# A change to a kernel

A Trainium2 kernel in raw Bass. Each change is traced through the code before it is run; then its result is given, and at the end why.

## The inputs

From the reference program:

~~~python
kernel_name = 'mk_xattn_ffn_d1_seqx_r8_828e6c'
~~~

The reference program's inputs, by name, type and shape:

~~~text
x: float32 [64, 128, 128]
ctx_768: float32 [64, 77, 96]
L0_xattn_q_w: float32 [128, 128]
L0_xattn_q_b: float32 [128]
L0_xattn_kv_w: float32 [96, 256]
L0_xattn_kv_b: float32 [256]
L0_xattn_proj_w: float32 [128, 128]
L0_xattn_proj_b: float32 [128]
L0_ffn_gamma: float32 [128]
L0_ffn_beta: float32 [128]
L0_ffn_router_w: float32 [8, 128]
L0_ffn_W1: float32 [8, 128, 512]
L0_ffn_W2: float32 [8, 512, 128]
~~~

## The kernel

This version passes the check below. Parts that the changes do not touch are left out, as marked.

~~~python
from contextlib import ExitStack
import concourse.bass as bass
from concourse import mybir
F = mybir.dt.float32
R = mybir.dt.float32r
U32 = mybir.dt.uint32
ALU = mybir.AluOpType
ACT = mybir.ActivationFunctionType
AX = mybir.AxisListType
NB, S, D = 64, 128, 128
CS, CD = 77, 96
H, HD = 16, 8
E, FF = 8, 512
BLK = 512
NBLK = (2 * NB * S + E * (BLK - 1)) // BLK
AREA = NB * S + BLK
K1 = 18
NYO = 8
ROW = 144
NC = NB // 4
TC = 4 * S
KC = 4 * CS
SCALE = float(HD) ** -0.5
# ... lines 24 to 30 stand in the diff
    def __getitem__(self, name):
        if name not in self.made:
            self.made[name] = self.ctx.enter_context(self.nc.semaphore("s_" + name))
        return self.made[name]
class Waiter:
    def __init__(self, eng, sems):
        self.eng, self.sems, self.met = eng, sems, {}
    def wait_ge(self, name, value):
        if value > self.met.get(name, 0):
            self.met[name] = value
            self.eng.wait_ge(self.sems[name], value)
def stage_order():
    at = lambda c, *names: [(n, c) for n in names] if 0 <= c < NC else []
    gap = lambda n: [None] * n
    def front(c0, i):
        c, n = c0 + 1, c0 + 2
        if i == 0:
            return at(c, "CT", "CH", "CL", "XT", "XP")
        if i == 1:
            return at(c, "KP", "QP", "KH") + at(n, "LX") + at(c, "KL", "QH", "QL") + [None]
        if i == 2:
            two = [("KG", c, 0), ("KG", c, 1), ("KG", c, 2), ("KG", c, 3), ("QG", c, 0), ("QG", c, 1)]
            return (two if 0 <= c < NC else []) + at(n, "A0", "A1", "A2") + (at(n, "WP") if n == 0 else [])
        two = [("QG", c, 2), ("QG", c, 3)]
# ... lines 55 to 64 stand in the diff
            out += [("SW", c, j)] + gap(5 if c < NC - 4 else 2)
        return out
    def table(k):
        return ([("TA", k, j) for j in range(13)] + gap(8) + [("TM", k), ("TE", k)] + [("TA", k, j) for j in range(13, 18) if k == 1])
    def counted(c):
        i = COUNTED.index(c)
        return ([("PD",)] if c == NC - 1 else []) + [("TN", i, j) for j in range(3)] + {NC - 4: table(1), NC - 1: table(2)}.get(c, [])
# ... lines 72 to 74 left out
    def put(step):
        if step:
            out.append(step)
            if step[:1] == ("TP",) and step[2] == 16:
                if blocks:
                    scatters.extend(("SW", step[1], j) for j in range(8))
                else:
                    tails[2] += gap(3) + rows(step[1])
            if step[:1] == ("TP",) and step[2] == 13 and step[1] in COUNTED:
# ... lines 84 to 88 left out
    for t in range(-8, NB + 4):
        c0, i = divmod(t, 4)
        if i == 1 and 0 <= c0 - 2 < NC:
            tails[0] += norms(c0 - 2)
        if i == 1 and 0 <= c0 - 3 < NC:
            tails[1] += router(c0 - 3)
        if t >= 4 and t % 6 == 4 and t // 6 < E:
            put(("WL", t // 6))
        if t >= 5 and t % 6 in (5, 0) and (t - 5) // 6 < E:
            put(("WS", (t - 5) // 6, 0 if t % 6 == 5 else 1))
        near = front(c0, i)
        steps = []
        if t % 2 == 1 and ok(t + 1):
            put(("KD", (t + 1) // 2))
# ... lines 103 to 109 stand in the diff
                steps.append((name, b, int(s[2:])) if s[2:] else (name, b))
        n = max(len(steps), 1)
        fed = 0
        for k in range(n):
            if k < len(steps):
# ... lines 115 to 121 left out
    tails[1] += gap(max(len(tails[0]) - len(tails[1]), 0) + 3) + router(NC - 2)
    tails[0] += norms(NC - 1)
    tails[1] += gap(max(len(tails[0]) - len(tails[1]), 0) + 5) + router(NC - 1)
# ... lines 125 to 128 left out
    for step in expert_steps():
        put(step)
        if step[0] in ("M1", "M2"):
# ... lines 132 to 135 left out
        if step[0] == "M1":
            late = step[1] >= (10 if step[2] == 3 else NBLK - 3)
# ... lines 138 to 142 left out
        if step[0] == "YT" and step[1] == NBLK - 1:
# ... lines 144 to 147 left out
BANKED = ("XT", "QP", "CT", "KP", "QG", "KG", "VP", "MT", "OT", "ON", "PR", "ZT", "RT", "LT", "RK", "TM")
def bank_uses(order):
# ... lines 150 to 153 left out
            k = 2 if late else n % 3
            uses[step] = (k, taken[k])
            taken[k] += 1
            n += 1
# ... lines 158 to 163 stand in the diff
    rest = list(range(NC))
    loaded = 0
    for k in range(4 * NBLK + LAG + 4):
        u, f = divmod(k, 4)
        if u < NBLK:
            out.append(("M1", u, f))
            if f == 3 and u + 3 < NBLK:
                out.append(("BW1", u + 3))
        if f == (3 if u < NBLK - 6 else 0) and 0 <= u - 2 < NBLK:
            out.append(("YT", u - 2))
        if f == 1 and u + 1 < NBLK:
            out.append(("BT", u + 1))
        k2 = k - LAG
        if 0 <= k2 < 4 * NBLK:
            u2, f2 = divmod(k2, 4)
            out.append(("M2", u2, f2))
            if f2 == 3:
                out.append(("YC", u2))
                if u2 + 3 < NBLK:
                    out.append(("BW2", u2 + 3))
        if f == 1 and u >= 2 and rest:
            out.append(("RL", rest.pop(0)))
        if f == 2 and u + 3 < NBLK:
            out.append(("BX", u + 3))
        if f == 0 and FIRST_SUM <= u < NBLK:
# ... lines 189 to 192 left out
            out.append(("YL", loaded))
            loaded += 1
    for c in range(loaded, NC + 2):
        if c < NC:
            out.append(("YL", c))
# ... lines 198 to 201 left out
def xattn_moe(nc, x, ctx_in, qw, qb, kw, kb, vw, vb, pw, pb, gam, bet, rwT, W1, W2, ident, sel, one24, iota, cst, tok, spare, out):
    st = ExitStack()
    with st:
        sems = Sems(nc, st)
# ... lines 206 to 208 left out
        xs = nc.dram_tensor("xs", (E * AREA + (E - 1) * BLK, ROW), F, kind="Internal").ap()
# ... lines 210 to 213 left out
        tri = tile(st, "tri", [128, 128])
        ones = tile(st, "ones", [128, 128])
        tri16 = tile(st, "tri16", [128, 16, 16])
        places = tile(st, "places", [128, 9])
        p512, eoff = places[:, 0:1], places[:, 1:9]
        eo2 = tile(st, "eo2", [128, 33])
        tokf = tile(st, "tokf", [128, 4], F, 2)
        dst = tile(st, "dst", [128, 4, 8])
        ws = tile(st, "ws", [128, 4, 512], R)
        idf = tile(st, "idf", [128, 128])
        selr = tile(st, "selr", [128, 16, 128], R)
        rwh, rwl = tile(st, "rw", [128, 128], R, 2)
        cols = tile(st, "cols", [128, 8])
        iot = tile(st, "iot", [128, 4, 8])
# ... lines 228 to 250 left out
        tsum = tile(st, "tsum", [128, 8], F, 2)
# ... lines 252 to 293 left out
        qd = tile(sa, "qd", [128, 2, 4, 4, S], R, 2)
        kd = tile(sa, "kd", [128, 2, 4, 4, CS], R, 2)
# ... lines 296 to 307 left out
        tris = tri16, tile(sb, "tri32", [128, 32, 32])
        cum = cum1, tris[1]
        xnb = tile(sb, "xnb", [128, TC], F, 2)
        gh, gl = tile(sb, "gh", [128, TC], R, 2), tile(sb, "gl", [128, TC], R, 2)
        sf = tile(sb, "sf", [128, TC], F, 3)
        sh = tile(sb, "sh", [128, TC], R, 6)
        sl = tile(sb, "sl", [128, TC], R, 6)
        w1 = [ws[:, 0:2, :]] + [t[:, :, :] for t in tile(sb, "w1o", [128, 2, 512], R, 2)]
        w2 = [ws[:, 2:4, :]] + [t[:, :, :] for t in tile(sb, "w2o", [128, 2, 512], R, 2)]
        yT = tile(sb, "yT", [128, TC], F, 2)
        yo = tile(sb, "yo", [128, 4, 128], F, NYO)
        w8 = tile(sb, "w8", [128, 4, 2, 8], F)
        w4 = tile(sb, "w4", [128, 4, 2], F, NYO + 4)
        to = tile(sb, "to", [128, 4], U32, NYO + 4)
        rr = tile(sb, "rr", [128, NC, TC])
        y0, y1 = tile(sb, "y0", [128, TC], F, 4), tile(sb, "y1", [128, TC], F, 4)
        sb.close()
        pt = lambda name, n: [st.enter_context(nc.psum_tensor(f"{name}{i}", [128, 512], F)) for i in range(n)]
        pm, ps, pT, po = pt("pm", 3), pt("ps", 2), pt("pt", 2), pt("po", 1)[0]
        order = stage_order()
        scored, layered, n, m = {}, {}, 0, 0
        for step in order:
            n += step[0] == "SC"
            m += step[0] == "M1"
            scored[step], layered[step] = n, m
        uses, taken_a = bank_uses(order)
# ... lines 334 to 339 stand in the diff
        rows_res = res.rearrange("b n d -> (b n) d")
        def bank(*step):
            s, n = uses[step]
            return pm[s], f"pm{s}", n
        def freed(*step):
            s, n = uses[step]
            return f"pm{s}", n + 1
        qc_done = lambda c, g: freed("QG", c, g)
        kc_done = lambda c, g: freed("KG", c, g)
        block = st.enter_context(nc.Block())
        @block.sync
        def _(eng):
            w = Waiter(eng, sems)
            def load(dst, src, name):
                eng.dma_start(dst, src).then_inc(sems[name], 16)
            def x_load(c):
                load(xin[c % 4][:, :, :], x[4 * c:4 * c + 4].rearrange("b n d -> n b d"), f"lx{c % 4}")
            def c_load(c):
                load(cin[c % 3][:, :, :], ctx_in[4 * c:4 * c + 4].rearrange("b m d -> m b d"), f"lc{c % 3}")
# ... lines 359 to 382 stand in the diff
                    load(kd[s][32 * j:32 * j + 24, :, :, j, :].rearrange("p i g m -> p (i g) m").bitcast(F),
                         kc[c % 2][32 * j:32 * j + 24, i:i + 2, :, :].rearrange("p i g m -> p (i g) m").bitcast(F), f"kd{s}")
            def QD(p):
# ... lines 386 to 392 stand in the diff
                    load(qd[s][32 * j:32 * j + 24, :, :, j, :].rearrange("p i g m -> p (i g) m").bitcast(F),
                         qc[c % 2][32 * j:32 * j + 24, i:i + 2, :, :].rearrange("p i g m -> p (i g) m").bitcast(F), f"qd{s}")
            def XS(c):
                w.wait_ge("xr", 4 * c + 4)
                load(res[4 * c:4 * c + 4].rearrange("b n d -> n b d"), xr[c % 2][:, :, :], f"sx{c % 2}")
            def WL(e_):
                s = e_ % 2
                w.wait_ge("wlo", 2 * (e_ - 1))
                load(wr[s][:, 0, :], W1[e_], f"wr{s}")
                load(wr[s][:, 1, :].rearrange("p (k d) -> p k d", k=4), W2v[e_], f"wr{s}")
            def WS(e_, k):
                if k:
                    w.wait_ge("wlo", 2 * e_ + 2)
                    load(wsd[e_].rearrange("a p w -> p a w"), ws[:, :, :].bitcast(F), "wst")
            def many(src, lo, hi, top):
                return list(nc.values_load_multi_w_load_instructions(src[0:1, lo:hi], engines=[mybir.EngineType.SP], min_val=0,
                                                                     max_val=top)[1])
            def PD():
                w.wait_ge("padi", 1)
                for at in many(padi, 0, E, E * AREA - BLK):
                    load(xs[bass.ds(at, BLK), :].rearrange("(p q) w -> p (q w)", p=128),
                         spare[0:BLK, :].rearrange("(p q) w -> p (q w)", p=128), "pads")
            at_row, at_exp = {}, {}
            def BX(u):
                if u not in at_row:
                    w.wait_ge("tab", 1 if u < K1 else 2)
                    top = min(u + 4, K1 if u < K1 else NBLK)
                    at_row.update(zip(range(u, top), many(offi, u, top, E * AREA + (E - 2) * BLK)))
                    at_exp.update(zip(range(u, top), many(ebi, u, top, E - 1)))
# ... lines 422 to 428 stand in the diff
                w.wait_ge("bT", u - 2)
                w.wait_ge("w8", u - 2)
                load(flat(xb[u % 3]), xs[bass.ds(at_row[u], BLK), :].rearrange("(p q) w -> p (q w)", p=128), f"xb{u % 3}")
            def BW1(u):
                w.wait_ge("wst", 16 * E)
                w.wait_ge("wlo", 2 * E)
                w.wait_ge("M1", 4 * (u - 2))
                if u == 1:
                    w.wait_ge(*freed("PR", NB - 1))
                load(w1[u % 3].bitcast(F), wsd[bass.ds(at_exp[u], 1), 0:2].rearrange("e a p w -> p (e a) w"), f"w1{u % 3}")
            def BW2(u):
                w.wait_ge("M2", 4 * (u - 2))
                load(w2[u % 3].bitcast(F), wsd[bass.ds(at_exp[u], 1), 2:4].rearrange("e a p w -> p (e a) w"), f"w2{u % 3}")
            def RL(c):
                w.wait_ge(*freed("PR", NB - 1))
                w.wait_ge(f"sx{c % 2}", 16 * (c // 2 + 1))
                load(rr[:, c, :], lines(rows_res, c), "rr")
            def YL(c):
                k = c % 4
                w.wait_ge(f"so{k}", 16 * (c // 4))
                last = K1 + 7 if c < 8 else K1 + 12 if c < 12 else K1 + 16 if c < 14 else NBLK - 1
                for s in range(NYO):
                    w.wait_ge(f"ys{s}", 64 * ((last - s) // NYO + 1))
                load(y0[k][:, :], lines(ys[0:NB * S], c), f"cb{k}")
                load(y1[k][:, :], lines(ys[NB * S:2 * NB * S], c), f"cb{k}")
            x_load(0)
            load(idf[:, :], ident, "ld_id")
            c_load(0)
            for dst, src in ((wst[:, 0, :], qw), (wst[0:CD, 1, :], kw), (wst[:, 2, 0:8], rwT), (cols[:, 0:1], qb),
                             (cols[:, 1:2], kb), (cols[:, 4:5], one24)):
                load(dst, src, "ld_w")
# ... lines 460 to 473 stand in the diff
            for k in range(4):
                w.wait_ge(f"so{k}", 16 * (NC // 4))
        @block.tensor
        def _(eng):
            w = Waiter(eng, sems)
            def three(dst, wh, wl, xh_, xl, name):
                eng.matmul(dst, wl, xh_, start=True, stop=False)
                eng.matmul(dst, wh, xh_, start=False, stop=False)
                eng.matmul(dst, wh, xl, start=False, stop=True).then_inc(sems[name], 1)
            def XT(c):
                w.wait_ge("ld_id", 16)
                w.wait_ge("xh", 4 * c + 4)
                t, s, n = bank("XT", c)
                w.wait_ge(s, n)
                for i in range(4):
                    ins = eng.transpose(t[:, i * 128:(i + 1) * 128], xh[c % 2][:, i, :], idf[:, :])
                ins.then_inc(sems["xT"], 1)
            def QP(c):
                w.wait_ge("c_lo", 3)
                w.wait_ge(*freed("XT", c))
                t, s, n = bank("QP", c)
                w.wait_ge(s, n)
                three(t[:, :], qwh[:, :], qwl[:, :], xTh[:, :], xTl[:, :], "q")
            def CT(c):
                w.wait_ge("ld_id", 16)
                w.wait_ge(f"lc{c % 3}", 16 * (c // 3 + 1))
                t, s, n = bank("CT", c)
                w.wait_ge(s, n)
                for i in range(4):
                    ins = eng.transpose(t[0:CD, i * CS:(i + 1) * CS], cin[c % 3][:, i, :], idf[0:CS, 0:CS])
                ins.then_inc(sems["cT"], 1)
            def KP(c):
                w.wait_ge("cl", c + 1)
                t, s, n = bank("KP", c)
                w.wait_ge(s, n)
                three(t[:, 0:KC], kwh[:, :], kwl[:, :], ch[:, :], cl[:, :], "k")
            def QG(c, g):
# ... lines 511 to 516 left out
            def KG(c, g):
# ... lines 518 to 523 left out
            def VP(c):
                w.wait_ge("ld_v", N_LDV)
                w.wait_ge(*freed("CT", c))
                t, s, n = bank("VP", c)
                w.wait_ge(s, n)
                for i in range(4):
                    ins = eng.matmul(t[0:CS, i * 128:(i + 1) * 128], cf[c % 2][:, i * CS:(i + 1) * CS], vwf[:, :],
                                     start=True, stop=True)
                ins.then_inc(sems["v"], 1)
            def SC(b, g):
                c, i, p, k = b // 4, b % 4, b // 2, 4 * b + g
                w.wait_ge(*qc_done(c, g))
                w.wait_ge(f"kd{p % 2}", 64 * (p // 2 + 1))
# ... lines 537 to 539 left out
            def MT(b):
# ... lines 541 to 543 left out
                eng.transpose(t[0:16, 0:128], mx[b % 2][:, :], idf[:, :]).then_inc(sems["mT"], 1)
            def ST(b, g):
                c, i, p, k = b // 4, b % 4, b // 2, 4 * b + g
                w.wait_ge(f"nm{b % 2}", 16 * (b // 2 + 1))
                w.wait_ge(f"qd{p % 2}", 64 * (p // 2 + 1))
# ... lines 549 to 551 left out
            def PV(b, g):
                c, i, k = b // 4, b % 4, 4 * b + g
                w.wait_ge(*freed("VP", c))
                w.wait_ge("c_v", N_CV)
# ... lines 556 to 558 left out
                for j in range(4):
                    ins = eng.matmul(po[32 * j:32 * j + 9, g * 128:(g + 1) * 128], v9[c % 2][:, i * H + 4 * g + j, :],
                                     P[k % 4][:, j * S:(j + 1) * S], start=True, stop=True)
                ins.then_inc(sems["Og"], 1)
            def OT(b):
# ... lines 564 to 566 left out
                for g in range(4):
                    ins = eng.transpose(t[:, g * 128:(g + 1) * 128], osb[b % 2][:, g, :], idf[:, :])
                ins.then_inc(sems["oX"], 1)
            def ON(b):
                w.wait_ge(*freed("OT", b))
                t, s, n = bank("ON", b)
                w.wait_ge(s, n)
                eng.transpose(t[:, 0:128], on[b % 2][:, :], idf[:, :]).then_inc(sems["onT"], 1)
            def PR(b):
                w.wait_ge(*freed("ON", b))
# ... lines 577 to 579 left out
            def ZT(c):
# ... lines 581 to 583 left out
                for i in range(4):
                    ins = eng.transpose(t[:, i * 128:(i + 1) * 128], zz[c % 2][:, i, 0:128], idf[:, :])
                ins.then_inc(sems["zT"], 1)
            def RT(c):
# ... lines 588 to 590 left out
                three(t[:, :], rwh[:, :], rwl[:, :], zh[:, :], zl[:, :], "rt")
            def LT(c):
# ... lines 593 to 595 left out
                for i in range(4):
                    ins = eng.transpose(t[:, i * 8:(i + 1) * 8], lg[:, i * 128:(i + 1) * 128], idf[0:8, 0:8])
                ins.then_inc(sems["lT"], 1)
            def RK(c):
                w.wait_ge("ld_v", N_LDV)
                w.wait_ge("mcum", c + 1)
                w.wait_ge("tsum", c + 1)
                t, s, n = bank("RK", c)
                w.wait_ge(s, n)
                eng.matmul(t[:, 0:8], tri[:, :], mcum[:, 4, :], start=True, stop=False)
                ins = eng.matmul(t[:, 0:8], ones[:, :], tsum[c % 2][:, :], start=False, stop=True)
                if c in COUNTED:
                    w.wait_ge("tsum", c + 2)
                    ins = eng.matmul(t[:, 8:16], ones[:, :], tsum[(c + 1) % 2][:, :], start=True, stop=True)
                ins.then_inc(sems["rk"], 1)
            def TM(k):
                w.wait_ge("ta", 13 if k == 1 else 31)
                t, s, n = bank("TM", k)
                w.wait_ge(s, n)
                m = 10 * (K1 if k == 1 else NBLK - K1)
                eng.matmul(t[:, 0:m], ones[:, :], flat(diag)[:, 0:m], start=True, stop=True).then_inc(sems["tm"], 1)
            def BT(u):
# ... lines 618 to 624 stand in the diff
            def M1(u, f):
# ... lines 626 to 634 stand in the diff
                w.wait_ge("sl", k + 1)
                if k == 0:
                    w.wait_ge("pm0", before[0])
                    w.wait_ge("osb", NB)
                if f == 0:
                    w.wait_ge("yT", u - 1)
                t = (pm[0], po)[u % 2]
                fs = slice(f * 128, (f + 1) * 128)
                eng.matmul(t[:, :], w2[u % 3][:, 1, fs], sh[k % 6][:, :], start=(f == 0), stop=False)
                eng.matmul(t[:, :], w2[u % 3][:, 0, fs], sh[k % 6][:, :], start=False, stop=False)
# ... lines 645 to 657 stand in the diff
                      "OT": OT, "ON": ON, "PR": PR, "ZT": ZT, "RT": RT, "LT": LT, "RK": RK, "TM": TM, "BT": BT, "M1": M1, "M2": M2,
                      "YT": YT}
            for name, *at in order:
                if name in stages:
                    stages[name](*at)
# ... lines 663 to 668 stand in the diff
            def XT(c):
                t, s, _ = bank("XT", c)
# ... lines 671 to 679 stand in the diff
                w.wait_ge("q", c + 1)
                w.wait_ge("ql", c)
                eng.activation(qf[:, :], t[:, :], ACT.Identity, bias=cols[:, 0:1], scale=SCALE).then_inc(sems[s], 1)
            def CT(c):
                t, s, _ = bank("CT", c)
                w.wait_ge("cT", c + 1)
# ... lines 686 to 691 stand in the diff
                w.wait_ge("kl", c)
                eng.activation(kf[:, :], t[:, 0:KC], ACT.Identity, bias=cols[:, 1:2]).then_inc(sems[s], 1)
                if c == 0:
                    sel_copy(2)
                    sel_copy(3)
            def QG(c, g):
                t, s, _ = bank("QG", c, g)
                w.wait_ge("qc", 4 * c + g + 1)
                if c >= 2:
                    w.wait_ge("S", 16 * (c - 1))
                    for p in (2 * c - 4, 2 * c - 3):
                        w.wait_ge(f"qd{p % 2}", 64 * (p // 2 + 1))
                eng.copy(qc[c % 2][:, :, g, :], t[:, :].rearrange("p (i n) -> p i n", i=4)).then_inc(sems[s], 1)
            def KG(c, g):
                t, s, _ = bank("KG", c, g)
                w.wait_ge("kc", 4 * c + g + 1)
                if c >= 2:
                    w.wait_ge("T", 16 * (c - 1))
                    for p in (2 * c - 4, 2 * c - 3):
                        w.wait_ge(f"kd{p % 2}", 64 * (p // 2 + 1))
                eng.activation(kc[c % 2][:, :, g, :], t[:, 0:KC].rearrange("p (i n) -> p i n", i=4), ACT.Identity,
                               bias=cols[:, 4:5]).then_inc(sems[s], 1)
            def MT(b):
                t, s, _ = bank("MT", b)
                w.wait_ge("mT", b + 1)
# ... lines 717 to 724 stand in the diff
            def ST(b, g):
                k = 4 * b + g
                w.wait_ge("T", k + 1)
                w.wait_ge("Og", k - 3)
                eng.activation(P[k % 4][:, :], pT[k % 2][0:CS, :], ACT.Exp).then_inc(sems["p"], 1)
            def PV(b, g):
# ... lines 731 to 734 left out
                w.wait_ge("c_v", N_CV)
                eng.copy(osb[b % 2][:, :, :], po[:, :]).then_inc(sems["osb"], 1)
            def ON(b):
                t, s, _ = bank("ON", b)
                w.wait_ge("onT", b + 1)
                w.wait_ge("pr", b - 1)
                eng.copy(oT[b % 2][:, :], t[:, 0:128]).then_inc(sems[s], 1)
            def ZT(c):
                t, s, _ = bank("ZT", c)
                w.wait_ge("zT", c + 1)
                w.wait_ge("ld_v", N_LDV)
                w.wait_ge("zl", c - 1)
                eng.activation(xn[c % 2][:, :], t[:, :], ACT.Identity, bias=cols[:, 3:4],
                               scale=cols[:, 2:3]).then_inc(sems[s], 1)
            def RT(c):
# ... lines 750 to 752 left out
                eng.copy(lg[:, :], t[0:8, :]).then_inc(sems[s], 1)
# ... lines 754 to 756 left out
            def WS(e_, k):
# ... lines 758 to 760 left out
                eng.copy(ws[:, 2 * k, :], wr[s][:, k, :]).then_inc(sems["whi"], 1)
            def BT(u):
                w.wait_ge(*freed("PR", NB - 1))
                w.wait_ge("bT", u + 1)
                w.wait_ge("gl", u - 1)
# ... lines 766 to 772 stand in the diff
                w.wait_ge("M2", k - 5)
                eng.activation(sh[k % 6][:, :], t[:, :], ACT.Silu).then_inc(sems["sh"], 1)
            def YC(u):
                if SHARED <= u < FIRST_SUM:
                    return
                w.wait_ge("yT", u)
                w.wait_ge("M2", 4 * u + 4)
                w.wait_ge("yX", u - 1)
                eng.copy(yT[u % 2][:, :], (pm[0], po)[u % 2][:, :]).then_inc(sems["yT"], 1)
# ... lines 782 to 788 stand in the diff
                    stages[name](*at)
        @block.vector
        def _(eng):
            w = Waiter(eng, sems)
            def stats(c, k, src, *i4):
                if c >= 1:
                    w.wait_ge(f"mv{k}", 4 * c)
                for i in i4:
                    eng.bn_stats(bst[:, k, i, :], src[:, i, :]).then_inc(sems[f"bst{k}"], 1)
# ... lines 798 to 811 left out
            def WP(c):
# ... lines 813 to 816 left out
                eng.tensor_scalar(cols[:, 0:1], cols[:, 0:1], SCALE, None, ALU.mult).then_inc(sems["c_qb"], 1)
# ... lines 818 to 824 left out
            def XT(c):
                t, s, _ = bank("XT", c)
                w.wait_ge("xTh", c + 1)
                eng.tensor_tensor(xTl[:, :], t[:, :], xTh[:, :].bitcast(F), ALU.subtract).then_inc(sems[s], 1)
            def QH(c):
                w.wait_ge(*freed("QP", c))
# ... lines 831 to 835 left out
            def CH(c):
                w.wait_ge(*freed("CT", c))
# ... lines 838 to 842 left out
            def KH(c):
                w.wait_ge(*freed("KP", c))
                w.wait_ge("kc", 4 * c)
                eng.tensor_copy(kh[:, :], kf[:, :]).then_inc(sems["kh"], 1)
            def KL(c):
                w.wait_ge("kh", c + 1)
                eng.tensor_tensor(kl[:, :], kf[:, :], kh[:, :].bitcast(F), ALU.subtract).then_inc(sems["kl"], 1)
            def VP(c):
# ... lines 851 to 856 stand in the diff
                for i in range(4):
                    ins = eng.tensor_tensor(v9[c % 2][:, i * H:(i + 1) * H, 0:8],
                                            t[0:CS, i * 128:(i + 1) * 128].rearrange("p (h d) -> p h d", h=H),
                                            vbb[:, :].rearrange("p (h d) -> p h d", h=H), ALU.add)
                    if i == 3:
                        ins.then_inc(sems[s], 1)
# ... lines 863 to 868 left out
            def OT(b):
                t, s, _ = bank("OT", b)
                v = t[:, :].rearrange("p (h r) -> p h r", r=32)
                w.wait_ge("oX", b + 1)
                if b >= 2:
                    w.wait_ge(*freed("OT", b - 2))
# ... lines 875 to 877 left out
                eng.tensor_tensor(on[b % 2][:, :].rearrange("p (h d) -> p h d", d=8), v[:, :, 0:8],
                                  rd[b % 2][:, :].unsqueeze(2).to_broadcast([128, 16, 8]), ALU.mult).then_inc(sems[s], 1)
            def PR(b):
                c, i = b // 4, b % 4
                t, s, _ = bank("PR", b)
# ... lines 883 to 887 left out
            def B0(c):
                for b in range(4 * c, 4 * c + 4):
                    w.wait_ge(*freed("PR", b))
# ... lines 891 to 902 left out
            def ZH(c):
                w.wait_ge(*freed("ZT", c))
                w.wait_ge("rt", c)
                eng.tensor_copy(zh[:, :], xn[c % 2][:, :]).then_inc(sems["zh"], 1)
            def ZL(c):
# ... lines 908 to 922 left out
            def TP(c, k):
# ... lines 924 to 931 left out
                elif k == 2:
                    ready(c, "r4")
                    eng.tensor_tensor(p[:, 2, :, :], p[:, 1, :, :], r[:, 2, :].unsqueeze(2).to_broadcast([128, 4, 8]),
                                      ALU.mult).then_inc(sems["router"], 1)
# ... lines 936 to 946 left out
                elif k == 8:
                    ready(c, "r8")
                    w.wait_ge("ld_v", N_LDV)
# ... lines 950 to 952 left out
                elif k == 9:
                    ready(c, "oh")
                    w.wait_ge("c_v", N_CV)
                    eng.tensor_tensor(msk[:, 2:6, :], oh[b][:, 0, :, :], oh[b][:, 1, :, :], ALU.add).then_inc(sems["router"], 1)
                elif k == 10:
                    ready(c, "msk")
                    w.wait_ge("ld_t", 16)
# ... lines 960 to 963 left out
                    eng.tensor_tensor(zz[b][:, :, 128:136], msk[:, 2:6, :], p[:, 2, :, :], ALU.mult).then_inc(sems["wd"], 1)
# ... lines 965 to 967 left out
                elif k == 11:
# ... lines 969 to 972 left out
                    eng.tensor_tensor(zz[b][:, :, 136:144], msk[:, 2:6, :], dst[:, :, :], ALU.mult).then_inc(sems["wd"], 1)
                    eng.tensor_scalar(tokf[(c + 1) % 2][:, :], tokf[b][:, :], float(TC), None, ALU.add).then_inc(sems["router"], 1)
                elif k == 12:
                    w.wait_ge("mcum", c + 1)
                    w.wait_ge("tsum", c + 1)
                    eng.tensor_tensor(tsum[(c + 1) % 2][:, :], tsum[c % 2][:, :], mcum[:, 4, :], ALU.add).then_inc(sems["tsum"], 1)
                elif k == 13:
# ... lines 980 to 985 left out
                    if c in COUNTED:
                        eng.tensor_tensor(cnt[:, COUNTED.index(c), :], t[:, 8:16], eoff[:, :], ALU.subtract).then_inc(sems[s], 1)
                elif k == 14:
                    w.wait_ge(*freed("RK", c))
                    eng.tensor_tensor(psel[:, :, :, :], oh[b][:, :, :, :], pos[:, :, :].unsqueeze(1).to_broadcast([128, 2, 4, 8]),
                                      ALU.mult).then_inc(sems["router"], 1)
# ... lines 992 to 998 left out
            def WS(e_, k):
# ... lines 1000 to 1003 left out
            def TN(i, j):
                c = COUNTED[i]
                dst = (near[:, :], mid[:, :], span[0][:, 16:24], far[:, :], span[1][:, 32:40])[i]
                if j == 0:
                    w.wait_ge(*freed("RK", c))
                    eng.tensor_scalar(cnti[:, 0, :], cnt[:, i, :], 0 if i == 2 else BLK - 1, None, ALU.add).then_inc(sems["tn"], 1)
# ... lines 1010 to 1013 left out
                else:
                    w.wait_ge("tn", 3 * i + 2)
                    eng.tensor_copy(dst, cnti[:, 1, :]).then_inc(sems["tn"], 1)
            def TA(k, j):
# ... lines 1018 to 1020 left out
                step = lambda ins: ins.then_inc(sems["ta"], 1)
                if j == 0:
                    w.wait_ge("tn", 9 if k == 1 else 15)
                    if k == 2:
                        w.wait_ge(*freed("PR", NB - 1))
# ... lines 1026 to 1040 left out
                elif j == 5:
                    if k == 2:
                        eng.tensor_scalar(gone[1][:, 32:33], upto[1][:, 32:33], -1.0, None, ALU.mult).then_inc(sems["tx"], 1)
# ... lines 1044 to 1080 left out
            def BT(u):
                s = u % 2
                w.wait_ge(*freed("PR", NB - 1))
# ... lines 1084 to 1086 left out
                eng.tensor_tensor(w8[:, :, :, :], xb[u % 3][:, :, 128:144].rearrange("p q (a e) -> p q a e", a=2),
                                  tab[:, u, 2:10].unsqueeze(1).unsqueeze(1).to_broadcast([128, 4, 2, 8]), ALU.mult).then_inc(sems["w8"], 1)
                w.wait_ge("xnb", u + 1)
                w.wait_ge("M1", 4 * (u - 1))
                eng.tensor_copy(gh[s][:, :], xnb[s][:, :]).then_inc(sems["gh"], 1)
                w.wait_ge("gh", u + 1)
                eng.tensor_tensor(gl[s][:, :], xnb[s][:, :], gh[s][:, :].bitcast(F), ALU.subtract).then_inc(sems["gl"], 1)
                w.wait_ge("w8", u + 1)
                if u >= NYO + 4:
                    w.wait_ge(f"ys{(u - 4) % NYO}", 64 * ((u - 4) // NYO))
                eng.tensor_reduce(w4[u % (NYO + 4)][:, :, :].rearrange("p q a -> p (q a)"), w8[:, :, :, :].rearrange("p q a e -> p (q a) e"),
                                  AX.X, ALU.add).then_inc(sems["w4"], 1)
                w.wait_ge("w4", u + 1)
                eng.tensor_copy(to[u % (NYO + 4)][:, :], w4[u % (NYO + 4)][:, :, 1]).then_inc(sems["to"], 1)
            def M1(u, f):
                k = 4 * u + f
                w.wait_ge("sf", k + 1)
                w.wait_ge("sh", k + 1)
                w.wait_ge("M2", k - 5)
                eng.tensor_tensor(sl[k % 6][:, :], sf[k % 3][:, :], sh[k % 6][:, :].bitcast(F), ALU.subtract).then_inc(sems["sl"], 1)
            def YC(u):
                if not SHARED <= u < FIRST_SUM:
                    return
                s = u % 2
                w.wait_ge("yT", u)
                w.wait_ge("M2", 4 * u + 4)
                w.wait_ge("yX", u - 1)
                eng.tensor_copy(yT[s][:, :], (pm[0], po)[s][:, :]).then_inc(sems["yT"], 1)
            def YT(u):
                s = u % 2
                w.wait_ge("yX", u + 1)
# ... lines 1118 to 1124 stand in the diff
                w.wait_ge(f"cb{k}", 32 * (c // 4 + 1))
                eng.tensor_tensor(y1[k][:, :], y1[k][:, :], y0[k][:, :], ALU.add).then_inc(sems["ya"], 1)
                w.wait_ge("ya", c + 1)
                w.wait_ge("rr", 16 * NC)
                eng.tensor_tensor(y0[k][:, :], y1[k][:, :], rr[:, c, :], ALU.add).then_inc(sems["yr"], 1)
            eng.memset(po[:, :], 0.0).then_inc(sems["c_v"], 1)
            eng.memset(nhalf[:, :], -0.5).then_inc(sems["c_v"], 1)
            for i in range(2):
                eng.memset(v9[i][:, :, :], 1.0).then_inc(sems["c_v"], 1)
                eng.memset(osb[i][:, :, :], 0.0).then_inc(sems["c_v"], 1)
            eng.memset(ones[:, :], 1.0).then_inc(sems["c_v"], 1)
            eng.memset(msk[:, 0:2, :], 0.0).then_inc(sems["c_v"], 1)
            eng.memset(msum[:, 0:2, :], 0.0).then_inc(sems["c_v"], 1)
            eng.memset(mcum[:, 0, :], 0.0).then_inc(sems["c_v"], 1)
            for i in range(2):
                eng.memset(past[i][:, 0:1], 1.0).then_inc(sems["c_v"], 1)
# ... lines 1141 to 1148 stand in the diff
                      "YC": YC, "YT": YT, "YA": YA}
            for name, *at in order:
                if name in stages:
                    stages[name](*at)
# ... lines 1153 to 1161 stand in the diff
                w.wait_ge(f"mv{k}", 4 * c + 4)
                eng.tensor_scalar(ve[b][:, k, :], mv[b][:, k, :, 1], EPS, None, ALU.add).then_inc(sems[f"ve{k}"], 1)
                eng.tensor_scalar(ng[b][:, k, :], mv[b][:, k, :, 0], -1.0, None, ALU.mult).then_inc(sems[f"nm_{k}"], 1)
                w.wait_ge(f"ve{k}", c + 1)
                eng.tensor_tensor(rs[b][:, k, :], ve[b][:, k, :], nhalf[:, :], ALU.pow).then_inc(sems[f"rs{k}"], 1)
            def apply(c, k, dst, src, name):
                b = c % 2
                w.wait_ge(f"rs{k}", c + 1)
                for i in range(4):
                    eng.tensor_scalar(dst[:, i, :], src[:, i, :], ng[b][:, k, i:i + 1], rs[b][:, k, i:i + 1], ALU.add,
                                      ALU.mult).then_inc(sems[name], 1)
            def A2(c):
                moments(c, 0)
# ... lines 1175 to 1182 stand in the diff
                for i in range(4):
                    eng.tensor_tensor(xin[c % 4][:, i, :], xin[c % 4][:, i, :], pbb[:, :], ALU.add).then_inc(sems["xp"], 1)
            def B2(c):
                moments(c, 1)
# ... lines 1187 to 1199 left out
            def XR(c):
# ... lines 1201 to 1206 left out
            def pace(*step):
                w.wait_ge("S", scored[step])
                w.wait_ge("M1", layered[step])
            def SW(c, j):
# ... lines 1211 to 1215 left out
                at = bass.IndirectOffsetOnAxis(ap=idx[b][:, j:j + 1], axis=0)
                eng.indirect_dma_start(out=xs, out_offset=at, in_=zz[b][:, j % 4, :], in_offset=None).then_inc(sems[f"sw{b}"], 16)
            def SA(u, q):
                pace("SA", u, q)
                w.wait_ge("yo", u + 1)
# ... lines 1221 to 1227 stand in the diff
                    stages[name](*at)
def _selectors():
    import numpy as np
    sel = np.zeros((128, 16, 128), np.float32)
# ... lines 1232 to 1238 left out
def _constants():
    import numpy as np
    tri = np.triu(np.ones((128, 128), np.float32), 1)
    line = np.arange(128, dtype=np.float32).reshape(128, 1)
    tril = lambda n: np.tril(np.ones((n, n), np.float32)).reshape(n * n)
    off = np.arange(E, dtype=np.float32) * AREA
    rows = np.concatenate([tril(16), [0.0], off, off, off, off, off, [E * AREA], np.tile(np.arange(E), 4), [E - 1],
                           tril(32)]).astype(np.float32)
    out = np.concatenate([tri, np.broadcast_to(rows, (128, len(rows)))], axis=1)
    out[:, 384:385] = line * BLK
# ... lines 1249 to 1253 left out
def _spare_rows():
    import numpy as np
    rows = np.zeros((E, BLK, ROW), np.float32)
    line = np.arange(BLK).reshape(BLK, 1)
    rows[0, :, 136:144] = 2 * NB * S + BLK * np.arange(E).reshape(1, E) + line
    for k in range(1, E):
        rows[k, :, 136:144] = 2 * NB * S + BLK * (E - 1 + k) + line
    return rows.reshape(E * BLK, ROW)
def kernel(**inputs):
# ... lines 1263 to 1270 left out
    iota = np.broadcast_to(np.arange(8, dtype=np.float32), (128, 4, 8))
# ... lines 1272 to 1290 left out
~~~

## The check

Each version is built for the chip and then run in the instruction-level simulator with its race detector on. The run must end, and the outputs must be finite and agree with the reference within bounds. A version can fail by a data race, a semaphore race, a deadlock, NaN or inf, wrong values, a read of memory that it has not written, or a refusal by the build. The simulator fills memory that was never written with NaN and refuses most reads of bytes that still belong to an earlier tile. The race detector takes semaphore waits and drains, with what follows from them, as order. Queue order serves between TensorE's matmuls and transposes, except in the row-tile case below; on another engine it does not order a compute instruction's write after an earlier compute instruction's read, whatever the distance. It also counts as data races, when nothing orders them, two engines on one PSUM bank and 32-partition quadrant, reads included; two matmuls from different row tiles of one tiling mode into one bank and quadrant; and two Pool instructions in which different Q7 cores both read or both write the same 16 partitions, the cores being counted from each operand's start partition. A wait on an engine's compute instruction covers its earlier compute instructions. Most reads of SBUF or PSUM bytes last written under another tensor's name are refused, padding included.

## Change 1, to the kernel above

~~~diff
--- before.py
+++ after.py
@@ -24,7 +24,7 @@
 EPS = 1e-5
 TEMP = 1.5
 N_LDW, N_LDV, N_CV = 6 * 16, 13 * 16, 15
-SLOTS = "SC0 Pv2 ST0 ON SC1 Pv3 ST1 MT SC2 ST2 PR Pu0 OT SC3 ST3 Pu1"
+SLOTS = "SC0 Pv2 ST0 ON SC1 Pv3 ST1 MT SC2 ST2 MD PR Pu0 OT SC3 ST3 Pu1"
 class Sems:
     def __init__(self, nc, ctx):
         self.nc, self.ctx, self.made = nc, ctx, {}
@@ -55,10 +55,10 @@
         return (two if 0 <= c < NC else []) + at(c, "VP") + at(n, "XH")
     def norms(c):
         return (at(c, "B0", "B1", "B2") + gap(5) + at(c, "B3") + gap(12) + at(c, "C0", "C1", "C2") + gap(5) + at(c, "C3")
-                + at(c, "XR") + gap(12) + at(c, "XS", "ZT") + gap(4) + at(c, "ZH", "ZL"))
+                + at(c, "XR") + gap(12 if c < NC - 2 else 24) + at(c, "XS", "ZT") + gap(4) + at(c, "ZH", "ZL"))
     def router(c):
         return (gap(6 if c >= NC - 2 else 0) + at(c, "RT") + gap(6) + at(c, "LT") + gap(1) + at(c, "LS") + gap(2) + at(c, "LE") + gap(3)
-                + [("TP", c, k) for k in range(13)] + gap(8 if c >= NC - 3 else 1) + at(c, "RK") + gap(2) + [("TP", c, k) for k in range(13, 17)])
+                + [("TP", c, k) for k in range(13)] + gap(8 if c >= NC - 4 else 1) + at(c, "RK") + gap(2) + [("TP", c, k) for k in range(13, 17)])
     def rows(c):
         out = []
         for j in range(8):
@@ -103,7 +103,7 @@
         if t % 2 == 0 and ok(t):
             steps.append(("QD", t // 2))
         of = {"SC": ("SC", t), "ST": ("ST", t - 2), "Pv": ("PV", t - 3), "Pu": ("PV", t - 2), "ON": ("ON", t - 4),
-              "MT": ("MT", t - 1), "PR": ("PR", t - 4), "OT": ("OT", t - 3)}
+              "MT": ("MT", t - 1), "MD": ("MD", t - 1), "PR": ("PR", t - 4), "OT": ("OT", t - 3)}
         for s in SLOTS.split():
             name, b = of[s[:2]]
             if ok(b):
@@ -158,6 +158,7 @@
     return uses, taken
 LAG = 3
 SHARED = 10
+NARROW = 4 * (SHARED + 3)
 FIRST_SUM = 29
 def expert_steps():
     out = [("BX", 0), ("BW1", 0), ("BW2", 0), ("BX", 1), ("BW1", 1), ("BW2", 1), ("BX", 2), ("BW1", 2), ("BW2", 2), ("BT", 0)]
@@ -334,6 +335,10 @@
         before = bank_uses(order[:order.index(("BT", 0))])[1]
         flat = lambda t: t[:, :, :].rearrange("p a b -> p (a b)")
         hid = ps + pT
+        turned = lambda u: pT[1] if u < SHARED else pm[2]
+        hid_of = lambda k: hid[k % 3] if k < NARROW else hid[k % 4]
+        def hid_free(k):
+            return next((j + 1 for j in range(k - 1, -1, -1) if hid_of(j) is hid_of(k)), 0)
         W2v = W2.rearrange("e (k p) d -> e p k d", p=128)
         lines = lambda a, c: a[TC * c:TC * (c + 1), :].rearrange("(p q) d -> p (q d)", p=128)
         rows_out = out.rearrange("b n d -> (b n) d")
@@ -359,24 +364,25 @@
             def LX(c):
                 if c >= 4:
                     w.wait_ge(*freed("PR", 4 * (c - 4) + 3))
+                if c >= 2:
+                    w.wait_ge("nm0", 16 * (2 * (c - 2) + 1))
                 if c >= 1:
                     x_load(c)
                 if c >= 3:
                     w.wait_ge("cT", c - 2)
                 if c >= 1:
                     c_load(c)
+                if 4 <= c < 4 + E:
+                    rows_ = slice((c - 4) * (E - 1) * BLK // E, (c - 3) * (E - 1) * BLK // E)
+                    load(xs[E * AREA:, :][rows_, :].rearrange("(p q) w -> p (q w)", q=4), spare[BLK:, :][rows_, :].rearrange("(p q) w -> p (q w)", q=4), "pads")
             def sel_load(g):
                 w.wait_ge("c_sel", g - 1)
                 load(stg[g % 2][:, :, :], sel[:, 4 * g - 8:4 * g - 4, :], f"ld_sel{g % 2}")
-            def XT(c):
-                if c == 0:
-                    sel_load(2)
-                    sel_load(3)
             def KD(p):
                 c, i, s = p // 2, 2 * (p % 2), p % 2
                 for g in range(4):
                     w.wait_ge(*kc_done(c, g))
-                w.wait_ge("c_kd", s + 1)
+                w.wait_ge(*(("c_kd", 1), ("c_kz", 7))[s])
                 if p >= 2:
                     w.wait_ge("S", 8 * (p - 1))
                 for j in range(4):
@@ -386,7 +392,7 @@
                 c, i, s = p // 2, 2 * (p % 2), p % 2
                 for g in range(4):
                     w.wait_ge(*qc_done(c, g))
-                w.wait_ge("c_qd", s + 1)
+                w.wait_ge(*(("c_qd", 1), ("c_qz", 8))[s])
                 if p >= 2:
                     w.wait_ge("T", 8 * (p - 1))
                 for j in range(4):
@@ -422,7 +428,7 @@
                     for s in range(2):
                         w.wait_ge(f"sw{s}", 128 * ((NC - 2 - s) // 2 if u < K1 else NC // 2))
                     if u >= K1:
-                        w.wait_ge("pads", 16 * (E + 1))
+                        w.wait_ge("pads", 16 * (E + E))
                 if u == 1:
                     w.wait_ge(*freed("PR", NB - 1))
                     load(flat(tris[1]), cst[:, 459:], "ld_b")
@@ -460,14 +466,15 @@
             for g in range(2):
                 load(stg[g][:, :, :], sel[:, 8 + 4 * g:12 + 4 * g, :], f"ld_sel{g}")
             for dst, src in ((vwf[:, :], vw), (pwf[:, :], pw), (vbb[:, :], vb), (pbb[:, :], pb), (cols[:, 2:3], gam),
-                             (cols[:, 3:4], bet), (iot[:, :, :], iota), (tri[:, :], cst[:, 0:128]),
-                             (flat(tri16), cst[:, 128:384]), (places[:, :], cst[:, 384:393]),
+                             (cols[:, 3:4], bet), (iot[:, :, :], iota), (places[:, :], cst[:, 384:393])):
+                load(dst, src, "ld_v")
+            sel_load(2)
+            sel_load(3)
+            for dst, src in ((tri[:, :], cst[:, 0:128]), (flat(tri16), cst[:, 128:384]),
                              (eo2[:, :], cst[:, 393:426]), (pair[0][:, 1, :], cst[:, 426:442]), (pair[1][:, 1, :], cst[:, 426:459])):
                 load(dst, src, "ld_v")
             load(tokf[0][:, :], tok, "ld_t")
-            load(xs[E * AREA:, :].rearrange("(p q) w -> p (q w)", q=4), spare[BLK:, :].rearrange("(p q) w -> p (q w)", q=4), "pads")
-            w.wait_ge("ld_t", 16)
-            stages = {"LX": LX, "XT": XT, "KD": KD, "QD": QD, "XS": XS, "WL": WL, "WS": WS, "PD": PD, "BX": BX, "BW1": BW1, "BW2": BW2, "RL": RL, "YL": YL}
+            stages = {"LX": LX, "KD": KD, "QD": QD, "XS": XS, "WL": WL, "WS": WS, "PD": PD, "BX": BX, "BW1": BW1, "BW2": BW2, "RL": RL, "YL": YL}
             for name, *at in order:
                 if name in stages:
                     stages[name](*at)
@@ -618,7 +625,6 @@
                 w.wait_ge(f"xb{u % 3}", 16 * (u // 3 + 1))
                 w.wait_ge("pm1", before[1])
                 w.wait_ge("xnb", u)
-                w.wait_ge("yo", min(u - 3, SHARED))
                 for q in range(4):
                     ins = eng.transpose(pm[1][:, q * 128:(q + 1) * 128], xb[u % 3][:, q, 0:128], idf[:, :])
                 ins.then_inc(sems["bT"], 1)
@@ -626,9 +632,11 @@
                 k = 4 * u + f
                 w.wait_ge(f"w1{u % 3}", 16 * (u // 3 + 1))
                 w.wait_ge("gl", u + 1)
-                w.wait_ge("sh", k - 3)
+                w.wait_ge("sh", hid_free(k))
+                if k >= NARROW:
+                    w.wait_ge("yo", SHARED)
                 fs = slice(f * 128, (f + 1) * 128)
-                three(hid[k % 4][:, :], w1[u % 3][:, 0, fs], w1[u % 3][:, 1, fs], gh[u % 2][:, :], gl[u % 2][:, :], "M1")
+                three(hid_of(k)[:, :], w1[u % 3][:, 0, fs], w1[u % 3][:, 1, fs], gh[u % 2][:, :], gl[u % 2][:, :], "M1")
             def M2(u, f):
                 k = 4 * u + f
                 w.wait_ge(f"w2{u % 3}", 16 * (u // 3 + 1))
@@ -645,13 +653,11 @@
                 eng.matmul(t[:, :], w2[u % 3][:, 0, fs], sl[k % 6][:, :], start=False, stop=(f == 3)).then_inc(sems["M2"], 1)
             def YT(u):
                 w.wait_ge("yT", u + 1)
-                if u < SHARED:
-                    w.wait_ge("xnb", min(u + 4, NBLK))
-                else:
+                w.wait_ge("yo", u)
+                if u >= SHARED:
                     w.wait_ge("pm2", taken_a[2])
-                    w.wait_ge("yo", u)
                 for q in range(4):
-                    ins = eng.transpose(pm[1 if u < SHARED else 2][:, q * 128:(q + 1) * 128], yT[u % 2][:, q * 128:(q + 1) * 128], idf[:, :])
+                    ins = eng.transpose(turned(u)[:, q * 128:(q + 1) * 128], yT[u % 2][:, q * 128:(q + 1) * 128], idf[:, :])
                 ins.then_inc(sems["yX"], 1)
             w.wait_ge("c_v", N_CV)
             stages = {"XT": XT, "QP": QP, "CT": CT, "KP": KP, "QG": QG, "KG": KG, "VP": VP, "SC": SC, "MT": MT, "ST": ST, "PV": PV,
@@ -663,6 +669,10 @@
         @block.scalar
         def _(eng):
             w = Waiter(eng, sems)
+            def kd_clear(a, b):
+                flat_kd = kd[1][:, :, :, :, :].rearrange("p i g j m -> p (i g j m)")
+                for k in range(a, b):
+                    eng.copy(flat_kd[:, 352 * k:352 * (k + 1)], po[:, 0:352]).then_inc(sems["c_kz"], 1)
             def sel_copy(g):
                 w.wait_ge(f"ld_sel{g % 2}", 16 * (g // 2 + 1))
                 eng.copy(selr[:, (4 * g + 8) % 16:(4 * g + 8) % 16 + 4, :], stg[g % 2][:, :, :]).then_inc(sems["c_sel"], 1)
@@ -671,9 +681,6 @@
                 w.wait_ge("xT", c + 1)
                 w.wait_ge("q", c)
                 eng.copy(xTh[:, :], t[:, :]).then_inc(sems["xTh"], 1)
-                if c == 0:
-                    sel_copy(0)
-                    sel_copy(1)
             def QP(c):
                 t, s, _ = bank("QP", c)
                 w.wait_ge("c_qb", 1)
@@ -686,6 +693,11 @@
                 if c >= 2:
                     w.wait_ge("v", c - 1)
                 eng.copy(cf[c % 2][:, :], t[0:CD, 0:KC]).then_inc(sems[s], 1)
+                if c == 0:
+                    kd_clear(0, 3)
+                    sel_copy(0)
+                    sel_copy(1)
+                    kd_clear(3, 7)
             def KP(c):
                 t, s, _ = bank("KP", c)
                 w.wait_ge("k", c + 1)
@@ -717,8 +729,9 @@
                 if b >= 2:
                     w.wait_ge(f"nm{b % 2}", 16 * (b // 2))
                 eng.copy(nm[b % 2][:, :], t[0:16, 0:128]).then_inc(sems[s], 1)
+            def MD(b):
                 w.wait_ge(*freed("MT", b))
-                w.wait_ge("c_qd", b // 2 % 2 + 1)
+                w.wait_ge(*(("c_qd", 1), ("c_qz", 8))[b // 2 % 2])
                 w.wait_ge("T", 4 * (b - 3))
                 eng.dma_start(qd[b // 2 % 2][24:25, b % 2, :, :, :].rearrange("p g j n -> p (g j) n").bitcast(F),
                               nm[b % 2][:, :].bitcast(F)).then_inc(sems[f"nm{b % 2}"], 16)
@@ -766,7 +779,7 @@
                 eng.activation(xnb[u % 2][:, :], pm[1][:, :], ACT.Identity, bias=cols[:, 3:4], scale=cols[:, 2:3]).then_inc(sems["xnb"], 1)
             def M1(u, f):
                 k = 4 * u + f
-                t = hid[k % 4]
+                t = hid_of(k)
                 w.wait_ge("M1", k + 1)
                 w.wait_ge("sl", k - 2)
                 eng.activation(sf[k % 3][:, :], t[:, :], ACT.Silu).then_inc(sems["sf"], 1)
@@ -782,7 +795,11 @@
             def YS(c):
                 w.wait_ge("yr", c + 1)
                 eng.dma_start(lines(rows_out, c), y0[c % 4][:, :]).then_inc(sems[f"so{c % 4}"], 16)
-            stages = {"XT": XT, "QP": QP, "CT": CT, "KP": KP, "QG": QG, "KG": KG, "MT": MT, "ST": ST, "PV": PV, "ON": ON, "ZT": ZT,
+            w.wait_ge("c_v", 1)
+            flat_qd = qd[1][:, :, :, :, :].rearrange("p i g j n -> p (i g j n)")
+            for k in range(8):
+                eng.copy(flat_qd[:, 512 * k:512 * (k + 1)], po[:, :]).then_inc(sems["c_qz"], 1)
+            stages = {"XT": XT, "QP": QP, "CT": CT, "KP": KP, "QG": QG, "KG": KG, "MT": MT, "MD": MD, "ST": ST, "PV": PV, "ON": ON, "ZT": ZT,
                       "RT": RT, "LE": LE, "WS": WS, "BT": BT, "M1": M1, "YC": YC, "YS": YS}
             for name, *at in order:
                 if name in stages:
@@ -851,6 +868,8 @@
                 t, s, _ = bank("VP", c)
                 w.wait_ge("v", c + 1)
                 w.wait_ge("ld_v", N_LDV)
+                if c == 0:
+                    eng.tensor_scalar(tsum[0][:, :], eoff[:, :], 1.0 / 128, None, ALU.mult).then_inc(sems["tsum"], 1)
                 w.wait_ge("c_v", N_CV)
                 if c >= 2:
                     w.wait_ge("Og", 16 * (c - 1))
@@ -1118,7 +1137,7 @@
                 w.wait_ge("w4", u + 1)
                 if u >= NYO:
                     w.wait_ge(f"ys{u % NYO}", 64 * (u // NYO))
-                eng.tensor_tensor(yo[u % NYO][:, :, :], pm[1 if u < SHARED else 2][:, :].rearrange("p (q d) -> p q d", q=4),
+                eng.tensor_tensor(yo[u % NYO][:, :, :], turned(u)[:, :].rearrange("p (q d) -> p q d", q=4),
                                   w4[u % (NYO + 4)][:, :, 0:1].to_broadcast([128, 4, 128]), ALU.mult).then_inc(sems["yo"], 1)
             def YA(c):
                 k = c % 4
@@ -1141,8 +1160,6 @@
                 eng.memset(upto[i][:, 0:1], 0.0).then_inc(sems["c_v"], 1)
             eng.memset(past[1][:, 33:34], 0.0).then_inc(sems["c_v"], 1)
             eng.memset(span[0][:, 0:8], 0.0).then_inc(sems["c_v"], 1)
-            w.wait_ge("ld_v", N_LDV)
-            eng.tensor_scalar(tsum[0][:, :], eoff[:, :], 1.0 / 128, None, ALU.mult).then_inc(sems["tsum"], 1)
             stages = {"A0": A0, "A1": A1, "A2": A2, "WP": WP, "XT": XT, "QH": QH, "QL": QL, "CH": CH, "CL": CL, "KH": KH, "KL": KL,
                       "VP": VP, "SC": SC, "OT": OT, "PR": PR, "B0": B0, "B1": B1, "B2": B2, "C0": C0, "C1": C1, "C2": C2,
                       "ZH": ZH, "ZL": ZL, "LT": LT, "LS": LS, "TP": TP, "WS": WS, "TN": TN, "TA": TA, "TE": TE, "BT": BT, "M1": M1,
@@ -1153,9 +1170,6 @@
         @block.gpsimd
         def _(eng):
             w = Waiter(eng, sems)
-            def clear(i):
-                eng.memset(kd[i][:, :, :, :, :].bitcast(F), 0.0).then_inc(sems["c_kd"], 1)
-                eng.memset(qd[i][:, :, :, :, :].bitcast(F), 0.0).then_inc(sems["c_qd"], 1)
             def moments(c, k):
                 b = c % 2
                 w.wait_ge("c_v", N_CV)
@@ -1175,8 +1189,6 @@
             def XH(c):
                 w.wait_ge("xT", c - 1)
                 apply(c, 0, xh[c % 2], xin[c % 4], "xh")
-                if c == 0:
-                    clear(1)
             def XP(c):
                 w.wait_ge("ld_v", N_LDV)
                 w.wait_ge("xh", 4 * c + 4)
@@ -1221,7 +1233,8 @@
                 w.wait_ge("to", u + 1)
                 at = bass.IndirectOffsetOnAxis(ap=to[u % (NYO + 4)][:, q:q + 1], axis=0)
                 eng.indirect_dma_start(out=ys, out_offset=at, in_=yo[u % NYO][:, q, :], in_offset=None).then_inc(sems[f"ys{u % NYO}"], 16)
-            clear(0)
+            eng.memset(kd[0][:, :, :, :, :].bitcast(F), 0.0).then_inc(sems["c_kd"], 1)
+            eng.memset(qd[0][:, :, :, :, :].bitcast(F), 0.0).then_inc(sems["c_qd"], 1)
             stages = {"A2": A2, "XH": XH, "XP": XP, "B2": B2, "B3": B3, "C2": C2, "C3": C3, "XR": XR, "SW": SW, "SA": SA}
             for name, *at in order:
                 if name in stages:
~~~

### Trace

1. Hunks in diff order.
   - `SLOTS` gains `MD`. `norms` has a gap of 24 for c>=14. `router(12)` gets gap 8 where it had 1. `of` maps `MD` to t-1.
   - `NARROW` = 4*13 = 52. `turned`, `hid_of` and `hid_free` choose among `ps0, ps1, pT0, pT1, pm2`.
   - Sync: `LX` gains an `nm0` wait and eight pads slices. `XT` goes, and its `sel_load` calls move to the preamble. `KD`/`QD` wait on `c_kz`/`c_qz` for slot 1. The pads total becomes 16*(E+E). The `ld_t` wait goes.
   - Tensor: `BT` loses its `yo` wait. `M1` and `YT` get new banks and waits.
   - Scalar: zero copies from `po` into `kd[1]` and `qd[1]`, `sel_copy(0/1)` moves to `CT(0)`, and `MT` splits off `MD`.
   - Vector: the `tsum[0]` start value moves into `VP(0)`, and the preamble `ld_v` wait goes. `yo` reads `turned(u)`.
   - Pool: slot 1 memsets are removed.

2. Extents of the zero copies. `qd[1]` has 2*4*4*128 = 4096 elements per partition, and eight copies of 512 cover 0..4095. `kd[1]` has 2*4*4*77 = 2464, and 7*352 = 2464. `kd_clear(0,3)` and `kd_clear(3,7)` make seven `c_kz`. All 128 partitions are written. ScalarE may read PSUM and write SBUF, and `eng.copy` writes R from F as `sel_copy` does.

3. Does `po` hold zeros during those copies? `eng.memset(po[:, :], 0.0)` is the first `c_v` increment, and scalar begins with `w.wait_ge("c_v", 1)`. Vector's later memsets go to SBUF, so no bank collision arises. TensorE next writes `po` in `PV(0)`, which needs `P`, written by scalar's exp long after `CT(0)`. Its own wait line is left out, but those copies precede the exp on the scalar queue, and a wait on the exp covers them. `KD(1)` waits `c_kz` 7; `QD(1)` and `MD(2)`, `MD(3)` wait `c_qz` 8. Slot 0 has one memset and one increment on each of `c_kd` and `c_qd`, matching value 1. Closed.

4. Can the preamble lock up? Sync now runs `sel_load(2)`, waiting `c_sel` 1, and `sel_load(3)`, waiting `c_sel` 2, before the last five `ld_v` loads. Those increments come from scalar `CT(0)`. It needs `cT` 1; tensor `CT(0)` needs `ld_id`, `lc0` and `c_v`, all issued earlier or free of waits. `sel_copy(0)` and `(1)` need `ld_sel0/1` at 16, queued before. No link goes through `ld_v` or a later sync step. `stg[0]` is overwritten only after `c_sel` 1 and `stg[1]` after 2. `KP(0)` still supplies copies 3 and 4.

5. `ld_v` count: the first list is vwf, pwf, vbb, pbb, gam, bet, iota, places = 8; the second is tri, tri16, eo2 and two pairs = 5. The total is 13, matching `13 * 16`. With vector's early wait gone, the steps before `VP(0)` are A0, A1, WP, XT, QH, QL, CH, CL, KH and KL. The printed ones touch nothing from that list; part of WP is left out. `VP(0)` waits `N_LDV` and then writes `tsum[0]` from `eoff`. `RK(0)` waits `tsum` 1, and `TP(0,12)` comes much later, so the count stays in step. Tensor, pool and scalar `ZT` keep their own waits.

6. The removed sync `ld_t` wait: the vector step `TP` k==10 has `w.wait_ge("ld_t", 16)` before the token values are used. That closes it.

7. Pads. For c = 4..11 the slice is 448*(c-4) to 448*(c-3). The last ends at 3584 = 7*512, the size of `spare[BLK:]` and of the tail of `xs`. 448 divides by 4. Eight increments plus eight from `PD` give 16*16 = 256 = 16*(E+E). All of `LX(4..11)` precede the expert phase. For u < 18 no pads wait existed earlier either. Could table 1 point into that tail? The table arithmetic is partly left out, but the tables' contents do not change.

8. The new `LX` wait. `LX(c)` stands at t = 4(c-2)+1 and waits 16*(2(c-2)+1), which is `MD(4(c-2))`, at that same t. c=2: t=1, `MD(0)`, value 16. c=9: t=29, b=28, value 240 = 16*15. c=15: t=53, b=52, value 432 = 16*27. Could `MD(b)` need something sync issues after `LX(c)`? It follows SC(b) of t-1, with `KD(b/2)` issued at t-2. The ST steps before it are of b = t-2, whose `QD` stands at t-3. A scalar `WS` at such a t needs the `WL` of t-1. Chunk c itself is first used by A0 at t+1. Sync's `KD` at this t is put first and waits `S` >= 8(p-1), all earlier scores. No cycle.

9. `MD` apart from `MT`. `MT(b)` copies into `nm[b%2]` and increments its bank semaphore; `MD` waits `freed("MT", b)`, so the DMA reads finished bytes. It stands later in the same t, and ST(b) comes at t+1, waiting `nm` 16*(b//2+1). `MT(b+2)` waits the DMA before overwriting `nm`. The target row 24 was last read by ST(b-4): `T` >= 4(b-3) is exactly its four groups. `QD` with j=0 writes rows 0..23, which is disjoint.

10. Hidden-layer banks. k=0,1,2 use ps0, ps1, pT0; k=3 returns to ps0 and waits `sh` 1. A middle trip, k=30, waits 28. `sh` is the second scalar read of the bank, so `sf`, earlier in the queue, is covered. At the seam: k=52 uses ps0, last used by 51, waits 52; k=53 uses ps1, last 49, waits 50; k=54 uses pT0, last 50, waits 51; k=55 uses pT1, no earlier M1, waits 0, but `yo` 10 was waited from k=52 on. k=56 waits 53. The last, k = 4*NBLK-1, waits k-3. The `is` test compares the list's own objects, so it works.

11. Does the three-bank ring lock? Tensor M1(k) waits `sh` k-2, made by scalar M1(k-3), which needs `M1` k-2, `sl` k-5 and `M2` k-8. Tensor issued M2(k-4) before M1(k). At k=52 scalar k=51 needs `sl` 49 and `M2` 46, both available. `yo` 10 needs `YT(9)`, placed after M1(11,3), k=47, before 52. Closed.

12. pT1 as transpose bank. `YT(0)` waits `yT` 1, a scalar copy after every exp of `ST`, so the old reader of pT1 is done. `YT(u)` waits `yo` u, vector's read of the previous result. `YT(9)` is followed in pT1 by M1 k=55 after `yo` 10. `YT(10)` uses pm2 with `pm2` at `taken_a[2]` and `yo` 10. pm1 now belongs to BT alone: scalar's read gives `xnb` u before BT(u) writes, so the dropped `yo` wait protected nothing still there. No open accumulation group shares pT1 with a transpose: `three` runs its group without a break, and its first matmul has `start=True`, which clears the bits as the Trainium skill's PSUM page describes.

13. The shifted tails. `router(12)` ends seven entries later. `BX(0)` waits `sw0` at 128*7, including chunk 12's scatters, while `pace` makes `SW` wait for the M1 steps placed before it. If `SW(12, j)` fell after M1(0,0), that would be a cycle. `router(12)` enters at t=61, is 44 entries long, and about 27 row entries follow; t runs to 67, and a slot list has 17 entries. Likewise `YT(10)` waits for all late pm2 uses, with 12 extra gap entries for c=14 and 15. The feeding lines (115 to 121, most of 125 to 147) are left out, so the placement is not settled here. Nothing printed shows a crossing.

14. Forecast. No certain fault was found. The riskiest new access is the transpose of `YT` into pT1 beside the M1 ring, closed by `w.wait_ge("yo", SHARED)` from k=52 and `w.wait_ge("yo", u)`. The zero copies out of `po` are closed by `c_v` 1. What remains open is a schedule deadlock from the longer tails, whose deciding lines are left out. The version is expected to pass.

Verdict before the run: it passes the check (chance of passing: 77 in 100).

### Result

The version passed the check. It also gave the right result on a Trainium2 chip.

## Why change 1 passed

A near version deadlocked:

~~~text
DeadlockException: Deadlock detected!
simulate(): machine quiescent with 9 timeline(s) still parked — deadlock:
  Core 0: ACT is stuck at I-8413 (DMACopy, kernel.py:736): s_c_qd (Sem116) is 1 and must be >= 2. Everything found on this core that adds to it has run; PL I-15486 (Memset, kernel.py:1237) is the last in program order.
  Core 0: PE is stuck at I-2551 (EventSemaphore, just before kernel.py:557): s_nm0 (Sem120) is 16 and must be >= 32. ACT I-8413 (DMACopy, kernel.py:736) would add 16, but ACT is stuck at it; 30 more instructions would add to it.
[cut]
~~~

From that version to this one:

~~~diff
--- before.py
+++ after.py
@@ -429,5 +429,5 @@
                         w.wait_ge(f"sw{s}", 128 * ((NC - 2 - s) // 2 if u < K1 else NC // 2))
                     if u >= K1:
-                        w.wait_ge("pads", 16 * (E + 1))
+                        w.wait_ge("pads", 16 * (E + E))
                 if u == 1:
                     w.wait_ge(*freed("PR", NB - 1))
@@ -732,5 +732,5 @@
             def MD(b):
                 w.wait_ge(*freed("MT", b))
-                w.wait_ge("c_qd", b // 2 % 2 + 1)
+                w.wait_ge(*(("c_qd", 1), ("c_qz", 8))[b // 2 % 2])
                 w.wait_ge("T", 4 * (b - 3))
                 eng.dma_start(qd[b // 2 % 2][24:25, b % 2, :, :, :].rearrange("p g j n -> p (g j) n").bitcast(F),
~~~

A wait must ask for no more than its remaining increments can give; this rule comes from the code and the message. The change removes Pool's slot 1 memsets, so `c_qd` and `c_kd` end at 1. Slot 1 of `qd` is cleared by eight ScalarE copies, each adding 1 to `c_qz`. Every user of slot 1 must follow that move. `QD` and `KD` do, and the easily missed third user is `MD`, with `(("c_qd", 1), ("c_qz", 8))[b // 2 % 2]`.

The near version kept `w.wait_ge("c_qd", b // 2 % 2 + 1)` there. For b=2 it asks for 2. The message shows `s_c_qd` at 1, needing 2, with the single Memset already run, and ACT stuck at I-8413. TensorE then waits for `s_nm0` at 32, which is 16*(2//2+1), the value that `MD(2)` would complete. Before the change, `clear(1)` supplied the second increment.

The copies themselves are safe: `c_v` 1 orders them after the zeroing of `po`, and they cover 8*512 = 4096 and 7*352 = 2464 elements.

The differing pads target is separate: eight slices plus eight `PD` loads make 256, while the near version's 144 could pass before all landed. No run shows a failure from that value alone.

The trace in hindsight. The forecast was right. Step 3 decided it: it follows `c_qz` 8 to `QD(1)`, `MD(2)` and `MD(3)`, and counts one increment on `c_qd`. Step 9 settles the `MD` order and step 7 the 256 of the pads.

On recount, one statement is false: step 5's list of the vector steps before `VP(0)` omits `A2`, which vector's stages name and `stage_order` places beside A0 and A1. The bodies of A0 and A1 and of vector's `A2` are also not printed, so what they touch was not read. Step 13 rested on left-out lines about where the tails land; the pass settles that no deadlock arises there in this version. Step 7 could not read from the partly left-out table arithmetic whether early blocks read the pads tail, and leaned on the tables' contents not changing. Step 3 left `PV`'s wait on `P` unseen, and step 5 part of `WP` and the bodies of A0, A1 and `A2`; the passing run reported no fault at any of them. The final mention of a possible schedule deadlock is closed by the run.

To carry over. When a change moves one slot's clearing to another engine and semaphore, list every wait on the old semaphore, including waits before DMAs into single rows, and compare each target with the increments that remain.
